# A change to a kernel

A Trainium2 kernel in raw Bass. Each change is traced through the code before it is run; then its result is given, and at the end why.

## The inputs

From the reference program:

~~~python
kernel_name = 'mk_xattn_ffn_d1_seqx_r8_e52e14'
~~~

The reference program's inputs, by name, type and shape:

~~~text
x: float32 [32, 56, 128]
ctx_1024: float32 [32, 1500, 128]
L0_xattn_Wq: float32 [128, 128]
L0_xattn_Wk: float32 [128, 128]
L0_xattn_Wv: float32 [128, 128]
L0_xattn_gru_wih: float32 [384, 128]
L0_xattn_gru_whh: float32 [384, 128]
L0_xattn_gru_bih: float32 [384]
L0_xattn_gru_bhh: float32 [384]
L0_xattn_slot_norm_w: float32 [128]
L0_xattn_input_norm_w: float32 [128]
L0_ffn_router_w: float32 [8, 128]
L0_ffn_w1: float32 [8, 512, 128]
L0_ffn_w2: float32 [8, 128, 512]
~~~

## The kernel

This version passes the check below. Parts that the changes do not touch are left out, as marked.

~~~python
# ... lines 1 to 4 stand in the diff
ACT = mybir.ActivationFunctionType
F32, F16 = mybir.dt.float32, mybir.dt.float16
AX_X = mybir.AxisListType.X
BATCH, SLOTS, D = 32, 56, 128
TOKENS = 1500
TP = 125
CHUNKS = TOKENS // TP
HALF = CHUNKS // 2
HI, LO = 0, 1
# ... lines 14 to 26 stand in the diff
CTILES = 2 * CHUNKS // TILE_TURNS
EXPERTS, HIDDEN = 8, 512
HC = HIDDEN // D
CH = EXPERTS * HC
HRING = 4
PADW = PW + D - ROWS
WTILES = EXPERTS
SCALE = float(D) ** -0.5
CTX_UP, QK_UP, ATTN_UP, W_UP = 64.0, 64.0, 2.0 ** 15, 64.0
EPS_RMS, EPS_ATTN, EPS_LN = 1e-6, 1e-6, 1e-5
DMA = 16
XDMA_ROWS = 112
def slot_attention_moe(nc, x, ctx, wq, wk, wv, wih, whh, bih, bhh, slot_w, input_w, router, w1, w2, out):
    with ExitStack() as stack:
        def sb(name, shape, dt=F32):
            return stack.enter_context(nc.sbuf_tensor(name, shape, dt))
        def psum(name, shape):
            return stack.enter_context(nc.psum_tensor(name, shape, F32))
        def sem(name):
            return stack.enter_context(nc.semaphore(name))
        ctx_raw = sb("ctx_raw", [128, RAW, CHUNKS, D])
        ctx_rows = sb("ctx_rows", [128, PAIR, 2, CHUNKS, D], F16)
        ctx_cols = sb("ctx_cols", [128, PAIR, 2, CHUNKS, D], F16)
        ssq = sb("ssq", [128, 2, CHUNKS])
        ctx_ms = sb("ctx_ms", [128, 2, CHUNKS])
        ctx_rstd = sb("ctx_rstd", [128, 2, CHUNKS])
        soft = sb("soft", [128, 4, CHUNKS, SLOTS])
        attn = sb("attn", [128, 3, 2, CHUNKS, SLOTS], F16)
# ... lines 55 to 66 stand in the diff
        npre = sb("npre", [128, GW])
        cand = sb("cand", [128, GW])
        diff = sb("diff", [128, GW])
        x_in = sb("x_in", [ROWS, RT, D])
        acc = sb("acc", [ROWS, RT, D])
        normed = sb("normed", [ROWS, RT, D])
# ... lines 73 to 77 left out
        ycols16 = sb("ycols16", [128, 2, PW], F16)
        hid32 = sb("hid32", [128, 2, PW])
        hidden = sb("hidden", [128, HRING, 2, PADW], F16)
        w1_t = sb("w1_t", [128, 2, EXPERTS, HIDDEN], F16)
        w2_t = sb("w2_t", [128, 2, EXPERTS, HIDDEN], F16)
        router_raw = sb("router_raw", [EXPERTS, D])
        router_t = sb("router_t", [128, EXPERTS])
        early = soft[:, :, :, :].rearrange("p r c k -> p (r c k)")
# ... lines 86 to 91 left out
        wx_t = sb("wx_t", [128, 3 * D])
        wh_t = sb("wh_t", [128, 3 * D])
        wqk = sb("wqk", [128, D])
        vec_raw = sb("vec_raw", [8, D])
        vec = sb("vec", [128, 8])
        key_scale = sb("key_scale", [128, 1])
        value_scale = sb("value_scale", [128, 1])
        half_rz = sb("half_rz", [128, 2])
        ident = sb("ident", [128, 128])
# ... lines 101 to 107 stand in the diff
        mhalf = sb("mhalf", [128, CHUNKS])
        rank = sb("rank", [ROWS, RT, EXPERTS])
        rs_z = sb("rs_z", [ROWS, RT, EXPERTS])
        rs_e = sb("rs_e", [ROWS, RT, EXPERTS])
        rs_p = sb("rs_p", [ROWS, RT, EXPERTS])
        rs_k = sb("rs_k", [ROWS, RT, EXPERTS])
        rs_1 = sb("rs_1", [ROWS, RT, EXPERTS])
        rs_q = sb("rs_q", [ROWS, RT, EXPERTS])
        rs_m = sb("rs_m", [ROWS, RT])
        mix = sb("mix", [ROWS, RT, EXPERTS])
# ... lines 118 to 123 stand in the diff
        stage_loaded = [sem("stage_loaded0"), sem("stage_loaded1")]
        ctx_loaded = [sem(f"ctx_loaded{r}") for r in range(RAW)]
        x_loaded, out_stored = sem("x_loaded"), sem("out_stored")
        setup_mm, setup_copied = sem("setup_mm"), sem("setup_copied")
        wtile_turned, wtile_copied = sem("wtile_turned"), sem("wtile_copied")
        squared, ssq_ready, ctx_scaled = sem("squared"), sem("ssq_ready"), sem("ctx_scaled")
        rows_hi_ready, rows_ready, ctx_turned = sem("rows_hi_ready"), sem("rows_ready"), sem("ctx_turned")
# ... lines 131 to 141 stand in the diff
        wtile_hi = sem("wtile_hi")
        normed_ready, normed_turned, cols_ready = sem("normed_ready"), sem("normed_turned"), sem("cols_ready")
        logits_ready, router_shift, router_exp = sem("logits_ready"), sem("router_shift"), sem("router_exp")
        up_ready, gelu_ready, hid_hi_ready = sem("up_ready"), sem("gelu_ready"), sem("hid_hi_ready")
        hid_ready, down_ready, mixed = sem("hid_ready"), sem("down_ready"), sem("mixed")
        dve_order, act_order, pool_order = sem("dve_order"), sem("act_order"), sem("pool_order")
        LN_PER = 2
        def nth(i, per, n):
            return i * per + n
        def wait(eng, semaphore, value):
            eng.wait_ge(semaphore, value)
        def wait_reuse(eng, semaphore, i, per, n):
            if n >= 1:
                eng.wait_ge(semaphore, nth(i, per, n))
        class Chain:
            def __init__(self, eng, semaphore):
                self.eng, self.semaphore, self.base, self.count = eng, semaphore, 0, 0
            def enter(self, base):
                self.base, self.count = base, 0
            def link(self, ins):
                self.count += 1
                ins.then_inc(self.semaphore, 1)
                self.eng.wait_ge(self.semaphore, self.base + self.count)
# ... lines 165 to 173 stand in the diff
        def cols_tile(b, t):
            flat = ctx_cols[:, b].rearrange("p h c d -> p (h c d)").bitcast(F32)
            return flat[:, t * BANK:(t + 1) * BANK]
        def batch_of(i, b):
            return i * PAIR + b
        block = stack.enter_context(nc.Block())
        @block.sync
        def _(sp):
            def load_ctx(j, b):
                r = b % RAW
                src = ctx[batch_of(j, b):batch_of(j, b) + 1] if isinstance(j, int) else ctx[bass.ds(batch_of(j, b), 1)]
                src = src.rearrange("o (p c) d -> p (o c) d", c=CHUNKS)
# ... lines 186 to 188 left out
                sp.dma_start(ctx_raw[XDMA_ROWS:TP, r], src[XDMA_ROWS:TP]).then_inc(ctx_loaded[r], DMA)
# ... lines 190 to 238 left out
        def _(pe):
            def turn_ctx(j, b, t):
# ... lines 241 to 247 left out
                bank = upd_ps[:, n % 2, :].bitcast(F16)
                for k in range(TILE_TURNS):
                    part, c = divmod(TILE_TURNS * t + k, CHUNKS)
                    mm = pe.transpose(bank[:, k * D:(k + 1) * D], ctx_rows[:, b, part, c, :], ident16[:, :])
                mm.then_inc(ctx_turned, 1)
            def turn_normed(n):
                wait(pe, normed_ready, n)
                for t in range(RT):
# ... lines 256 to 267 stand in the diff
                    wait(pe, cols_by_dve, nth(i, PAIR, b + 1))
                    wait(pe, cols_by_act, nth(i, 2 * PAIR, 2 * (b + 1)))
                wait_reuse(pe, shift_ready, i, STEPS, s - 1)
                for c in range(CHUNKS):
                    o = (c % HALF) * SLOTS
                    for n, (cp, qp) in enumerate(PRODUCTS):
                        mm = pe.matmul(score_ps[:, 2 * (s % 2) + c // HALF, o:o + SLOTS], ctx_cols[:, b, cp, c, :],
                                       qk[:, g, qp, (b % GROUP) * SLOTS:(b % GROUP + 1) * SLOTS],
                                       start=(n == 0), stop=(n == 2))
                mm.then_inc(scores_ready, 1)
            def update(i, s):
                b, gs = s % PAIR, s // GROUP
                wait(pe, attn_ready, nth(i, STEPS, s + 1))
                if s % GROUP == 0:
                    wait_reuse(pe, upd_normed, i, GSTEPS, gs - 1)
                o = (b % GROUP) * SLOTS
                for c in range(CHUNKS):
                    for n, (cp, ap) in enumerate(PRODUCTS):
                        pe.matmul(upd_ps[:, gs % 2, o:o + SLOTS], ctx_rows[0:TP, b, cp, c, :],
                                  attn[0:TP, s % 3, ap, c, :], start=(c == 0 and n == 0),
                                  stop=(c == CHUNKS - 1 and n == 2))
# ... lines 289 to 309 stand in the diff
                for k, (wp, yp) in enumerate(PRODUCTS):
                    mm = pe.matmul(score_ps[:, n % 2, 0:PW], w1_t[:, wp, e, c * D:(c + 1) * D], ycols16[:, yp, :],
                                   start=(k == 0), stop=(k == 2))
                mm.then_inc(up_ready, 1)
            def down(i, n):
                e, c = divmod(n, HC)
# ... lines 316 to 318 left out
                for t in range(RT):
                    for k, (hp, wp) in enumerate(PRODUCTS):
                        mm = pe.matmul(score_ps[:, 2 + e % 2, t * D:(t + 1) * D],
                                       hidden[:, n % HRING, hp, t * ROWS:t * ROWS + D],
                                       w2_t[:, wp, e, c * D:(c + 1) * D], start=(c == 0 and t == 0 and k == 0),
                                       stop=(c == HC - 1 and k == 2), skip_group_check=True)
                mm.then_inc(down_ready, 1)
            pe.wait_ge(consts_ready, 1)
            pe.wait_ge(vec_loaded, 4 * DMA)
            pe.transpose(gru_ps[:, 0, 0:8], vec_raw[:, :], ident[0:8, 0:8]).then_inc(setup_mm, 1)
# ... lines 329 to 333 left out
            for side in range(2):
                for g in range(3):
                    mm = pe.transpose(score_ps[:, 1 + side, g * D:(g + 1) * D], gru_raw[:, 3 * side + g, :], ident[:, :])
                mm.then_inc(setup_mm, 1)
            pe.wait_ge(router_loaded, DMA)
            pe.transpose(score_ps[:, 3, 0:EXPERTS], router_raw[:, :], ident[0:EXPERTS, 0:EXPERTS]).then_inc(setup_mm, 1)
# ... lines 340 to 343 left out
            for e in range(PREP):
                for t in (2 * e, 2 * e + 1):
                    if t < 2 * WTILES:
                        pe.wait_ge(stage_loaded[t % 2], DMA * (t // 2 + 1))
                        if t >= 4:
                            pe.wait_ge(wtile_copied, t - 3)
                        for c in range(HC):
                            mm = pe.transpose(score_ps[:, t % 4, c * D:(c + 1) * D], stage[:, t % 2, c, :], ident[:, :])
                        mm.then_inc(wtile_turned, 1)
                if e >= 2:
                    for t in range(CTILES):
# ... lines 355 to 373 stand in the diff
                    mm = pe.transpose(gru_ps[0:ROWS, 0, t * D:(t + 1) * D], cols, ident[:, :])
                mm.then_inc(h_turned, 1)
                turn_normed(nth(i, LN_PER, 2))
                wait(pe, cols_ready, nth(i, LN_PER, 2))
                for t in range(RT):
                    mm = pe.matmul(gru_ps[0:ROWS, 0, t * EXPERTS:(t + 1) * EXPERTS],
                                   ycols[:, t * ROWS:(t + 1) * ROWS], router_t[:, :], start=True, stop=True)
                mm.then_inc(logits_ready, 1)
# ... lines 382 to 384 left out
                for n in range(CH + 2):
# ... lines 386 to 389 left out
                    e, c = divmod(n, HC)
                    if more and e >= 2 and c < CTILES and n < CH:
                        turn_ctx(i + 1, e - 2, c)
                    if more and n == 4 * HC + 3:
                        turn_normed(nth(i + 1, LN_PER, 1))
                if more:
                    for b in (PAIR - 2, PAIR - 1):
                        for t in range(CTILES):
                            turn_ctx(i + 1, b, t)
# ... lines 399 to 409 stand in the diff
                    .then_inc(squared, 1)
            def rows_hi(j, b):
                wait(act, ctx_scaled, nth(j, PAIR, b + 1))
                nc.scalar.copy(ctx_rows[0:TP, b, HI], ctx_raw[0:TP, b % RAW]).then_inc(rows_hi_ready, 1)
            def copy_turned(j, b, t):
                wait(act, ctx_turned, nth(j, CTILES * PAIR, CTILES * b + t + 1))
                nc.scalar.copy(cols_tile(b, t), upd_ps[:, (CTILES * b + t) % 2, :]).then_inc(cols_by_act, 1)
# ... lines 417 to 430 stand in the diff
            copy_cols(hflat, 1)
            for e in range(PREP):
                if 1 <= e < PAIR:
                    square_ctx(0, e)
                for t in (2 * e, 2 * e + 1):
                    if t < 2 * WTILES:
                        act.wait_ge(wtile_turned, t + 1)
                        w = w1_t if t < WTILES else w2_t
                        nc.scalar.mul(w[:, HI, t % WTILES, :], score_ps[:, t % 4, :], W_UP).then_inc(wtile_hi, 1)
                if 1 <= e <= PAIR:
                    rows_hi(0, e - 1)
                if e >= 2:
# ... lines 443 to 480 stand in the diff
                wait(act, router_shift, nth(i, 1, 1))
                nc.scalar.activation(rs_e[:], rs_z[:], ACT.Exp).then_inc(router_exp, 1)
                act.preload_act_table(ACT.Gelu)
                for n in range(CH):
                    wait(act, up_ready, nth(i, CH, n + 1))
                    wait_reuse(act, hid_ready, i, CH, n - 1)
                    nc.scalar.activation(hid32[:, n % 2, :], score_ps[:, n % 2, 0:PW], ACT.Gelu, scale=1.0 / W_UP)\
# ... lines 488 to 490 left out
                    nc.scalar.copy(hidden[:, n % HRING, HI, 0:PW], hid32[:, n % 2, :]).then_inc(hid_hi_ready, 1)
                    e, c = divmod(n, HC)
# ... lines 493 to 510 left out
        def _(pool):
            chain = Chain(pool, pool_order)
            GRU_LINKS, CTX_LINKS, LN_LINKS = 2, 2, 1
            PRO = 4 + CTX_LINKS * PAIR + LN_LINKS
            PER = GRU_LINKS * GSTEPS + CTX_LINKS * PAIR + 2 * LN_LINKS
            def scale_ctx(j, b):
                r = b % 2
                wait(pool, ssq_ready, nth(j, PAIR, b + 1))
                chain.link(nc.gpsimd.tensor_tensor(ctx_ms[0:TP, r], ssq[0:TP, r], ssq_eps[0:TP, :], ALU.add))
                chain.link(nc.gpsimd.tensor_tensor(ctx_rstd[0:TP, r], ctx_ms[0:TP, r], mhalf[0:TP, :], ALU.pow))
                rows = ctx_raw[0:TP, b % RAW]
                nc.gpsimd.tensor_tensor(rows, rows, ctx_rstd[0:TP, r].unsqueeze(2).to_broadcast([TP, CHUNKS, D]),
                                        ALU.mult).then_inc(ctx_scaled, 1)
            def rstd_rows(n):
# ... lines 525 to 534 stand in the diff
                nc.gpsimd.memset(rank[:, :, e], float(EXPERTS - e))
            chain.link(nc.gpsimd.memset(mhalf[:, :], -0.5))
            chain.link(nc.gpsimd.tensor_copy(ident16[:, :], ident[:, :]))
            nc.gpsimd.tensor_copy(ones16[:, :], ones[:, :]).then_inc(consts_ready, 1)
            rstd_rows(1)
            for b in range(PAIR):
# ... lines 541 to 565 stand in the diff
                        scale_ctx(i + 1, e)
                        if e == 3:
                            rstd_rows(nth(i + 1, LN_PER, 1))
            with pool.Fori(0, NPAIR - 1) as i:
                body(i, True)
            body(NPAIR - 1, False)
# ... lines 572 to 580 stand in the diff
                nc.vector.tensor_reduce(ssq[0:TP, b % 2], squares(b), AX_X, ALU.add).then_inc(ssq_ready, 1)
            def rows_lo(j, b):
                wait(dve, rows_hi_ready, nth(j, PAIR, b + 1))
                nc.vector.tensor_tensor(ctx_rows[0:TP, b, LO], ctx_raw[0:TP, b % RAW], ctx_rows[0:TP, b, HI],
                                        ALU.subtract).then_inc(rows_ready, 1)
            def copy_turned(j, b):
                wait(dve, ctx_turned, nth(j, CTILES * PAIR, CTILES * b + 1))
                nc.vector.tensor_copy(cols_tile(b, 0), upd_ps[:, (CTILES * b) % 2, :]).then_inc(cols_by_dve, 1)
            def layernorm(src, n):
                for t in range(RT):
                    ins = nc.vector.bn_stats(stats[:, t, :], src[:, t, :])
                chain.link(ins)
                nc.vector.memset(spare[:, :], 0.0)
                for t in range(RT):
                    ins = nc.vector.bn_aggr(mv[:, t, :], stats[:, t, :])
                ins.then_inc(var_ready, 1)
                wait(dve, rstd_ready, n)
                for t in range(RT):
# ... lines 599 to 617 stand in the diff
            dve.wait_ge(setup_mm, 2)
            nc.vector.tensor_scalar(wqk[:, :], score_ps[:, 0, 0:D], vec[:, 6:7], None, ALU.mult).then_inc(setup_copied, 1)
            dve.wait_ge(x_loaded, DMA)
            layernorm(x_in, 1)
            dve.wait_ge(setup_mm, 3)
            nc.vector.tensor_copy(wih_t[:, :], score_ps[:, 1, 0:3 * D]).then_inc(setup_copied, 1)
            dve.wait_ge(setup_mm, 4)
            nc.vector.tensor_copy(wh_t[:, :], score_ps[:, 2, 0:3 * D]).then_inc(setup_copied, 1)
# ... lines 626 to 628 left out
            nc.vector.tensor_scalar(wx_t[:, :], score_ps[:, 0, 0:3 * D], value_scale[:, :], None, ALU.mult)\
                .then_inc(setup_copied, 1)
            for e in range(PREP):
                if e < PAIR:
                    sum_squares(0, e)
                for t in (2 * e, 2 * e + 1):
                    if t < 2 * WTILES:
                        dve.wait_ge(wtile_hi, t + 1)
                        w = w1_t if t < WTILES else w2_t
                        nc.vector.scalar_tensor_tensor(out=w[:, LO, t % WTILES, :], in0=score_ps[:, t % 4, :], scalar=W_UP,
                                                       in1=w[:, HI, t % WTILES, :], op0=ALU.mult, op1=ALU.subtract)\
# ... lines 640 to 644 left out
            def router_weights(i):
                def wide(a):
                    return a.unsqueeze(2).to_broadcast([ROWS, RT, EXPERTS])
                logits = gru_ps[0:ROWS, 0, 0:RT * EXPERTS].rearrange("p (t e) -> p t e", e=EXPERTS)
                wait(dve, logits_ready, nth(i, 1, 1))
                chain.link(nc.vector.tensor_reduce(rs_m[:], logits, AX_X, ALU.max))
                nc.vector.tensor_tensor(rs_z[:], logits, wide(rs_m[:]), ALU.subtract).then_inc(router_shift, 1)
                wait(dve, router_exp, nth(i, 1, 1))
                chain.link(nc.vector.tensor_reduce(rs_m[:], rs_e[:], AX_X, ALU.add))
                chain.link(nc.vector.reciprocal(rs_m[:], rs_m[:]))
                chain.link(nc.vector.tensor_tensor(rs_p[:], rs_e[:], wide(rs_m[:]), ALU.mult))
                def largest(src, dst):
                    chain.link(nc.vector.tensor_reduce(rs_m[:], src[:], AX_X, ALU.max))
                    chain.link(nc.vector.tensor_tensor(rs_k[:], src[:], wide(rs_m[:]), ALU.is_equal))
                    chain.link(nc.vector.tensor_tensor(rs_k[:], rs_k[:], rank[:], ALU.mult))
                    chain.link(nc.vector.tensor_reduce(rs_m[:], rs_k[:], AX_X, ALU.max))
                    chain.link(nc.vector.tensor_tensor(dst[:], rs_k[:], wide(rs_m[:]), ALU.is_equal))
                largest(rs_p, rs_1)
                chain.link(nc.vector.scalar_tensor_tensor(out=rs_q[:], in0=rs_1[:], scalar=-2.0, in1=rs_p[:],
                                                          op0=ALU.mult, op1=ALU.add))
                largest(rs_q, rs_z)
# ... lines 666 to 712 stand in the diff
                                        x_in[:].rearrange("p t d -> p (t d)"), ALU.add).then_inc(x1_ready, 1)
                wait(dve, x1_ready, nth(i, 1, 1))
                layernorm(acc, nth(i, LN_PER, 2))
                wait(dve, cols_ready, nth(i, LN_PER, 2))
                nc.vector.tensor_tensor(ycols16[:, LO, :], ycols[:, :], ycols16[:, HI, :], ALU.subtract)\
                    .then_inc(y_split, 1)
                first, second = router_weights(i)
                chain.link(nc.vector.tensor_tensor(mix[:], first[:], second[:], ALU.add))
                chain.link(nc.vector.scalar_tensor_tensor(out=mix[:], in0=mix[:], scalar=1.0 / W_UP, in1=rs_p[:],
                                                          op0=ALU.mult, op1=ALU.mult))
                for n in range(CH + HC):
                    e, c = divmod(n, HC)
                    if n < CH:
                        wait(dve, hid_hi_ready, nth(i, CH, n + 1))
                        nc.vector.tensor_tensor(hidden[:, n % HRING, LO, 0:PW], hid32[:, n % 2, :],
                                                hidden[:, n % HRING, HI, 0:PW], ALU.subtract).then_inc(hid_ready, 1)
                    if e >= 1 and c == 2:
# ... lines 730 to 732 left out
                        for t in range(RT):
                            ins = nc.vector.scalar_tensor_tensor(
                                out=acc[:, t, :], in0=score_ps[0:ROWS, 2 + (e - 1) % 2, t * D:(t + 1) * D],
                                scalar=mix[:, t, e - 1:e], in1=acc[:, t, :], op0=ALU.mult, op1=ALU.add)
# ... lines 737 to 757 left out
def kernel(**inputs):
    import numpy as _np
    import concourse.bacc as _bacc
    from concourse import mybir as _mybir
    from concourse.bass_utils import run_bass_kernel_spmd as _run
# ... lines 763 to 773 left out
~~~

## The check

Each version is built for the chip and then run in the instruction-level simulator with its race detector on. The run must end, and the outputs must be finite and agree with the reference within bounds. A version can fail by a data race, a semaphore race, a deadlock, NaN or inf, wrong values, a read of memory that it has not written, or a refusal by the build. The simulator fills memory that was never written with NaN and refuses most reads of bytes that still belong to an earlier tile.

## Change 1, to the kernel above

~~~diff
--- before.py
+++ after.py
@@ -1,4 +1,5 @@
 from contextlib import ExitStack
+import numpy as np
 import concourse.bass as bass
 from concourse import mybir
 from concourse.alu_op_type import AluOpType as ALU
@@ -14,13 +15,14 @@
 ITERS = 3
 PAIR = 8
 NPAIR = BATCH // PAIR
-GROUP = PAIR // 2
+GROUP = 2
+NG = PAIR // GROUP
 GW = GROUP * SLOTS
 PW = PAIR * SLOTS
 ROWS = 2 * SLOTS
 RT = PW // ROWS
 STEPS = ITERS * PAIR
-GSTEPS = ITERS * 2
+GSTEPS = ITERS * NG
 RAW = 2
 BANK = 512
 TILE_TURNS = 2 * BANK // D
@@ -55,12 +57,16 @@
         top = sb("top", [128, 2, CHUNKS])
         den = sb("den", [128, 2, CHUNKS])
         rden = sb("rden", [128, 2, CHUNKS])
-        h = sb("h", [128, 2, GW])
+        h = sb("h", [128, NG, GW])
+        q_scaled = sb("q_scaled", [128, GW])
         qk32 = sb("qk32", [128, GW])
-        qk = sb("qk", [128, 2, 2, GW], F16)
+        qk = sb("qk", [128, NG, 2, GW], F16)
         h_sq = sb("h_sq", [128, GW])
-        ln_ms = sb("ln_ms", [128, GW])
-        h_rstd = sb("h_rstd", [128, GW])
+        h_ms = sb("h_ms", [GW, 1])
+        h_rstd = sb("h_rstd", [GW, 1])
+        rstd_diag = sb("rstd_diag", [GW, GW])
+        gh_n = sb("gh_n", [128, GW])
+        z_gate = sb("z_gate", [128, GW])
         inv_sum = sb("inv_sum", [128, GW])
         upd = sb("upd", [128, GW])
         gates = sb("gates", [128, 2 * GW])
@@ -101,7 +107,10 @@
         ones = sb("ones", [128, 128])
         ident16 = sb("ident16", [128, 128], F16)
         ones16 = sb("ones16", [128, 128], F16)
-        eps_col = sb("eps_col", [128, 1])
+        half_col = sb("half_col", [128, 1])
+        h_eps = sb("h_eps", [GW, 1])
+        half_bhn = sb("half_bhn", [128, 1])
+        eps16 = sb("eps16", [1, 2, SLOTS], F16)
         ssq_eps = sb("ssq_eps", [128, CHUNKS])
         var_eps = sb("var_eps", [ROWS, RT])
         spare = sb("spare", [128, 1])
@@ -118,6 +127,7 @@
         score_ps = psum("score_ps", [128, 4, 512])
         upd_ps = psum("upd_ps", [128, 2, 512])
         gru_ps = psum("gru_ps", [128, 2, 512])
+        Q_COLS, RSTD_COLS, SSQ_COL = slice(0, GW), slice(GW, 2 * GW), slice(2 * GW, 2 * GW + 1)
         consts_ready = sem("consts_ready")
         wq_loaded, wk_loaded, wv_loaded = sem("wq_loaded"), sem("wk_loaded"), sem("wv_loaded")
         vec_loaded, gruw_loaded, router_loaded = sem("vec_loaded"), sem("gruw_loaded"), sem("router_loaded")
@@ -131,11 +141,17 @@
         cols_by_dve, cols_by_act = sem("cols_by_dve"), sem("cols_by_act")
         scores_ready, max_ready, shift_ready = sem("scores_ready"), sem("max_ready"), sem("shift_ready")
         exp_ready, den_ready, rden_ready = sem("exp_ready"), sem("den_ready"), sem("rden_ready")
+        den_scaled, inv_ready = sem("den_scaled"), sem("inv_ready")
         soft_ready, attn_hi_ready, attn_ready = sem("soft_ready"), sem("attn_hi_ready"), sem("attn_ready")
         upd_ready, upd_normed = sem("upd_ready"), sem("upd_normed")
         gates_mm, gates_tanh, npre_ready = sem("gates_mm"), sem("gates_tanh"), sem("npre_ready")
         cand_ready, h_ready = sem("cand_ready"), sem("h_ready")
-        h_squared, q_mm, h_rstd_ready, qk_ready = sem("h_squared"), sem("q_mm"), sem("h_rstd_ready"), sem("qk_ready")
+        h_squared, ssq_mm = sem("h_squared"), sem("ssq_mm")
+        h_ms_ready, h_rstd_ready = sem("h_ms_ready"), sem("h_rstd_ready")
+        diag_ready, rstd_spread = sem("diag_ready"), sem("rstd_spread")
+        q_mm, q_ready = sem("q_mm"), sem("q_ready")
+        qk32_ready, qk_hi_ready, qk_ready = sem("qk32_ready"), sem("qk_hi_ready"), sem("qk_ready")
+        ghn_mm, ghn_ready, z_ready = sem("ghn_mm"), sem("ghn_ready"), sem("z_ready")
         h_turned, x1_ready, var_ready, rstd_ready = sem("h_turned"), sem("x1_ready"), sem("var_ready"), sem("rstd_ready")
         pads_ready = sem("pads_ready")
         y_hi_ready, y_split = sem("y_hi_ready"), sem("y_split")
@@ -165,9 +181,17 @@
         PRODUCTS = ((HI, HI), (HI, LO), (LO, HI))
         LAG = 3
         PREP = PAIR + 2
-        def update_at(n):
+        ROUNDS = STEPS + LAG + GROUP
+        def gates_at(n):
             gs, rest = divmod(n - LAG - GROUP, GROUP)
-            return gs if gs >= 0 and rest == 0 else None
+            return gs if 0 <= gs < GSTEPS and rest == 0 else None
+        def slots_at(n):
+            return gates_at(n - 1)
+        def squares_at(n):
+            m, rest = divmod(n + 2, GROUP)
+            return m if n >= 0 and rest == 0 and m < GSTEPS else None
+        def queries_at(n):
+            return squares_at(n - 1)
         def squares(b):
             return ctx_cols[0:TP, b].rearrange("p h c d -> p (h c d)").bitcast(F32)\
                 .rearrange("p (c d) -> p c d", c=CHUNKS)
@@ -256,12 +280,18 @@
                     mm = pe.transpose(gru_ps[:, 1, t * ROWS:(t + 1) * ROWS], normed[:, t, :],
                                       ident[0:ROWS, 0:ROWS])
                 mm.then_inc(normed_turned, 1)
-            def queries(i, n, g):
-                wait(pe, h_squared, nth(i, GSTEPS, n + 1))
-                pe.matmul(gru_ps[:, 0, 0:GW], ones[:, :], h_sq[:, :], start=True, stop=True)
-                pe.matmul(gru_ps[:, 0, GW:2 * GW], wqk[:, :], h[:, g, :], start=True, stop=True).then_inc(q_mm, 1)
+            def queries(i, m):
+                g = m % NG
+                wait(pe, h_squared, nth(i, GSTEPS, m + 1))
+                pe.matmul(gru_ps[0:GW, 1, SSQ_COL], h_sq[:, :], ones[:, 0:1], start=True, stop=True)\
+                    .then_inc(ssq_mm, 1)
+                pe.matmul(gru_ps[:, 1, Q_COLS], wqk[:, :], h[:, g, :], start=True, stop=True).then_inc(q_mm, 1)
+            def spread_rstd(i, m):
+                wait(pe, diag_ready, nth(i, GSTEPS, m + 1))
+                pe.matmul(gru_ps[:, 1, RSTD_COLS], ones[0:GW, :], rstd_diag[:, :], start=True, stop=True)\
+                    .then_inc(rstd_spread, 1)
             def scores(i, s):
-                b, g = s % PAIR, (s % PAIR) // GROUP
+                b, g = s % PAIR, (s // GROUP) % NG
                 if s % GROUP == 0:
                     wait(pe, qk_ready, nth(i, GSTEPS, s // GROUP + 1))
                 if s < PAIR:
@@ -289,21 +319,24 @@
                 for c in range(CHUNKS):
                     for ap in (HI, LO):
                         mm = pe.matmul(upd_ps[:, gs % 2, GW + o:GW + o + SLOTS], ones16[0:TP, :],
-                                       attn[0:TP, s % 3, ap, c, :], start=(c == 0 and ap == HI),
-                                       stop=(c == CHUNKS - 1 and ap == LO))
+                                       attn[0:TP, s % 3, ap, c, :], start=(c == 0 and ap == HI), stop=False)
+                for part in (HI, LO):
+                    mm = pe.matmul(upd_ps[:, gs % 2, GW + o:GW + o + SLOTS], ones16[0:1, :], eps16[0:1, part, :],
+                                   start=False, stop=(part == LO))
                 mm.then_inc(upd_ready, 1)
-            def gate_products(i, gs):
-                g = gs % 2
+            GATE_COLS = [slice(k * GW, (k + 1) * GW) for k in range(4)]
+            def gates_of_slots(i, gs):
+                for part in range(3):
+                    cols = GATE_COLS[part if part < 2 else 3]
+                    mm = pe.matmul(gru_ps[:, 0, cols], wh_t[:, part * D:(part + 1) * D], h[:, gs % NG, :],
+                                   start=(part == 0), stop=(part == 2), skip_group_check=True)
+                mm.then_inc(ghn_mm, 1)
+            def gates_of_updates(i, gs):
                 wait(pe, upd_normed, nth(i, GSTEPS, gs + 1))
-                for part in range(2):
-                    o = part * GW
-                    pe.matmul(gru_ps[:, 0, o:o + GW], wx_t[:, part * D:(part + 1) * D], upd[:, :],
-                              start=True, stop=False)
-                    pe.matmul(gru_ps[:, 0, o:o + GW], wh_t[:, part * D:(part + 1) * D], h[:, g, :],
-                              start=False, stop=True)
-                pe.matmul(gru_ps[:, 1, 0:GW], wx_t[:, 2 * D:3 * D], upd[:, :], start=True, stop=True)
-                pe.matmul(gru_ps[:, 1, GW:2 * GW], wh_t[:, 2 * D:3 * D], h[:, g, :],
-                          start=True, stop=True).then_inc(gates_mm, 1)
+                for part in range(3):
+                    mm = pe.matmul(gru_ps[:, 0, GATE_COLS[part]], wx_t[:, part * D:(part + 1) * D], upd[:, :],
+                                   start=False, stop=True, skip_group_check=True)
+                mm.then_inc(gates_mm, 1)
             def up(i, n):
                 e, c = divmod(n, HC)
                 wait_reuse(pe, gelu_ready, i, CH, n - 1)
@@ -355,19 +388,24 @@
                         turn_ctx(0, e - 2, t)
             def body(i, more):
                 wait(pe, cols_ready, nth(i, LN_PER, 1))
-                queries(i, 0, 0)
-                wait(pe, qk_ready, nth(i, GSTEPS, 1))
-                queries(i, 1, 1)
-                for n in range(STEPS + GROUP):
-                    gs = update_at(n)
+                queries(i, 0)
+                spread_rstd(i, 0)
+                for n in range(ROUNDS):
+                    gs, m = gates_at(n), queries_at(n)
                     if n < STEPS:
                         scores(i, n)
                     if gs is not None:
-                        gate_products(i, gs)
+                        if gs >= 1:
+                            wait(pe, h_ready, nth(i, GSTEPS, gs))
+                        gates_of_slots(i, gs)
+                    if m is not None:
+                        spread_rstd(i, m)
+                    if gs is not None:
+                        gates_of_updates(i, gs)
                     if LAG <= n < STEPS + LAG:
                         update(i, n - LAG)
-                    if gs is not None and gs < GSTEPS - 2:
-                        queries(i, gs + 2, gs % 2)
+                    if squares_at(n) is not None:
+                        queries(i, squares_at(n))
                 wait(pe, h_ready, nth(i, GSTEPS, GSTEPS))
                 for t in range(RT):
                     cols = h[:, :, :].rearrange("p g w -> p (g w)")[:, t * ROWS:(t + 1) * ROWS]
@@ -399,11 +437,9 @@
             with pe.Fori(0, NPAIR - 1) as i:
                 body(i, True)
             body(NPAIR - 1, False)
-        LN_EXP, TANH = "natural_log_exp_and_others", "exp_and_others"
+        EXP_TANH = "exp_and_others"
         @block.scalar
         def _(act):
-            chain = Chain(act, act_order)
-            PER = GSTEPS
             def square_ctx(j, b):
                 wait(act, ctx_loaded[b % RAW], nth(j, 2 * DMA * (PAIR // RAW), 2 * DMA * (b // RAW + 1)))
                 nc.scalar.activation(squares(b), ctx_raw[0:TP, b % RAW], ACT.Square, scale=1.0 / CTX_UP)\
@@ -417,14 +453,23 @@
             def copy_cols(dst, n):
                 wait(act, normed_turned, n)
                 nc.scalar.copy(dst, gru_ps[:, 1, 0:PW]).then_inc(cols_ready, 1)
-            def square_h(i, n, g):
-                nc.scalar.activation(h_sq[:, :], h[:, g, :], ACT.Square).then_inc(h_squared, 1)
-            def rstd_h(i, n):
-                wait(act, q_mm, nth(i, GSTEPS, n + 1))
-                chain.link(nc.scalar.activation(ln_ms[:, :], gru_ps[:, 0, 0:GW], ACT.Ln,
-                                                bias=eps_col[:, :], scale=1.0 / D))
-                nc.scalar.activation(h_rstd[:, :], ln_ms[:, :], ACT.Exp, scale=-0.5).then_inc(h_rstd_ready, 1)
-            act.preload_act_table_set(LN_EXP)
+            def square_h(i, m):
+                if m >= NG:
+                    wait(act, h_ready, nth(i, GSTEPS, m - NG + 1))
+                wait_reuse(act, ssq_mm, i, GSTEPS, m)
+                nc.scalar.activation(h_sq[:, :], h[:, m % NG, :], ACT.Square).then_inc(h_squared, 1)
+            def sum_of_squares(i, m):
+                wait(act, ssq_mm, nth(i, GSTEPS, m + 1))
+                nc.scalar.activation(h_ms[:, :], gru_ps[0:GW, 1, SSQ_COL], ACT.Identity, bias=h_eps[:, :], scale=1.0)\
+                    .then_inc(h_ms_ready, 1)
+            def scale_q(i, m):
+                wait(act, q_mm, nth(i, GSTEPS, m + 1))
+                nc.scalar.activation(q_scaled[:, :], gru_ps[:, 1, Q_COLS], ACT.Copy, scale=key_scale[:, :])\
+                    .then_inc(q_ready, 1)
+            def qk_hi(i, m):
+                wait(act, qk32_ready, nth(i, GSTEPS, m + 1))
+                nc.scalar.copy(qk[:, m % NG, HI, :], qk32[:, :]).then_inc(qk_hi_ready, 1)
+            act.preload_act_table_set(EXP_TANH)
             act.wait_ge(pads_ready, 1)
             hflat = h[:, :, :].rearrange("p g w -> p (g w)")
             square_ctx(0, 0)
@@ -443,38 +488,45 @@
                     for t in (1, 2):
                         copy_turned(0, e - 2, t)
             def body(i, more):
-                chain.enter(i * PER)
-                act.preload_act_table_set(LN_EXP)
+                act.preload_act_table_set(EXP_TANH)
                 wait(act, cols_ready, nth(i, LN_PER, 1))
-                for g in range(2):
-                    square_h(i, g, g)
-                    rstd_h(i, g)
-                for n in range(STEPS + GROUP):
-                    gs = update_at(n)
-                    if n < STEPS:
-                        wait(act, shift_ready, nth(i, STEPS, n + 1))
-                        nc.scalar.activation(soft[0:TP, n % 4], soft[0:TP, n % 4], ACT.Exp, scale=1.0 / QK_UP)\
-                            .then_inc(exp_ready, 1)
+                square_h(i, 0)
+                sum_of_squares(i, 0)
+                scale_q(i, 0)
+                qk_hi(i, 0)
+                for n in range(ROUNDS):
+                    gs, done = gates_at(n), slots_at(n)
+                    if done is not None:
+                        wait(act, npre_ready, nth(i, GSTEPS, done + 1))
+                        nc.scalar.activation(cand[:, :], npre[:, :], ACT.Tanh, bias=vec[:, 2:3])\
+                            .then_inc(cand_ready, 1)
+                    if queries_at(n) is not None:
+                        sum_of_squares(i, queries_at(n))
+                        scale_q(i, queries_at(n))
+                        qk_hi(i, queries_at(n))
                     if 2 <= n < STEPS + 2:
                         s = n - 2
                         wait(act, soft_ready, nth(i, STEPS, s + 1))
                         wait_reuse(act, upd_ready, i, STEPS, s - 2)
                         nc.scalar.copy(attn[0:TP, s % 3, HI], soft[0:TP, s % 4]).then_inc(attn_hi_ready, 1)
+                    if n < STEPS:
+                        wait(act, shift_ready, nth(i, STEPS, n + 1))
+                        nc.scalar.activation(soft[0:TP, n % 4], soft[0:TP, n % 4], ACT.Exp, scale=1.0 / QK_UP)\
+                            .then_inc(exp_ready, 1)
                     if gs is not None:
-                        act.preload_act_table_set(TANH)
+                        wait(act, ghn_mm, nth(i, GSTEPS, gs + 1))
+                        nc.scalar.activation(gh_n[:, :], gru_ps[:, 0, 3 * GW:4 * GW], ACT.Identity,
+                                             bias=half_bhn[:, :], scale=0.5).then_inc(ghn_ready, 1)
                         wait(act, gates_mm, nth(i, GSTEPS, gs + 1))
                         for part in range(2):
                             nc.scalar.activation(gates[:, part * GW:(part + 1) * GW],
                                                  gru_ps[:, 0, part * GW:(part + 1) * GW], ACT.Tanh,
                                                  bias=half_rz[:, part:part + 1], scale=0.5).then_inc(gates_tanh, 1)
-                        wait(act, npre_ready, nth(i, GSTEPS, gs + 1))
-                        nc.scalar.activation(cand[:, :], npre[:, :], ACT.Tanh, bias=vec[:, 2:3])\
-                            .then_inc(cand_ready, 1)
-                        act.preload_act_table_set(LN_EXP)
-                        if gs < GSTEPS - 2:
-                            wait(act, h_ready, nth(i, GSTEPS, gs + 1))
-                            square_h(i, gs + 2, gs % 2)
-                            rstd_h(i, gs + 2)
+                        wait(act, gates_tanh, nth(i, 2 * GSTEPS, 2 * gs + 2))
+                        nc.scalar.activation(z_gate[:, :], gates[:, GW:2 * GW], ACT.Identity, bias=half_col[:, :],
+                                             scale=0.5).then_inc(z_ready, 1)
+                    if squares_at(n) is not None:
+                        square_h(i, squares_at(n))
                 wait(act, normed_turned, nth(i, LN_PER, 2))
                 nc.scalar.copy(ycols16[:, HI, :], gru_ps[:, 1, 0:PW]).then_inc(y_hi_ready, 1)
                 copy_cols(ycols[:, :], nth(i, LN_PER, 2))
@@ -525,10 +577,17 @@
                 wait(pool, var_ready, n)
                 chain.link(nc.gpsimd.tensor_tensor(row_var[:, :], mv[:, :, 1], var_eps[:, :], ALU.add))
                 nc.gpsimd.tensor_tensor(row_rstd[:, :], row_var[:, :], mhalf[0:ROWS, 0:RT], ALU.pow).then_inc(rstd_ready, 1)
+            def rstd_h(i, m):
+                wait(pool, h_ms_ready, nth(i, GSTEPS, m + 1))
+                nc.gpsimd.tensor_tensor(h_rstd[:, :], h_ms[:, :], mhalf[0:GW, 0:1], ALU.pow).then_inc(h_rstd_ready, 1)
             chain.link(nc.gpsimd.memset(ones[:, :], 1.0))
             chain.link(nc.gpsimd.affine_select(out=ident[:, :], in_=ones[:, :], compare_op=ALU.is_equal, fill=0.0,
                                                base=0, pattern=[[-1, 128]], channel_multiplier=1))
-            nc.gpsimd.memset(eps_col[:, :], EPS_RMS)
+            nc.gpsimd.memset(half_col[:, :], 0.5)
+            nc.gpsimd.memset(h_eps[:, :], D * EPS_RMS)
+            eps_hi = float(np.float16(EPS_ATTN * ATTN_UP))
+            nc.gpsimd.memset(eps16[:, HI, :], eps_hi)
+            nc.gpsimd.memset(eps16[:, LO, :], EPS_ATTN * ATTN_UP - eps_hi)
             nc.gpsimd.memset(ssq_eps[:, :], D * EPS_RMS / CTX_UP ** 2)
             nc.gpsimd.memset(var_eps[:, :], EPS_LN)
             for e in range(EXPERTS):
@@ -541,25 +600,29 @@
                 scale_ctx(0, b)
             def body(i, more):
                 chain.enter(PRO + i * PER)
-                for n in range(STEPS + GROUP):
-                    gs = update_at(n)
+                rstd_h(i, 0)
+                for n in range(ROUNDS):
+                    done = slots_at(n)
+                    if queries_at(n) is not None:
+                        rstd_h(i, queries_at(n))
+                    if done is not None:
+                        hg = h[:, done % NG, :]
+                        wait(pool, cand_ready, nth(i, GSTEPS, done + 1))
+                        wait(pool, z_ready, nth(i, GSTEPS, done + 1))
+                        chain.link(nc.gpsimd.tensor_tensor(diff[:, :], hg, cand[:, :], ALU.subtract))
+                        chain.link(nc.gpsimd.tensor_tensor(diff[:, :], diff[:, :], z_gate[:, :], ALU.mult))
+                        nc.gpsimd.tensor_tensor(hg, diff[:, :], cand[:, :], ALU.add).then_inc(h_ready, 1)
+                    if 2 <= n < STEPS + 2:
+                        s = n - 2
+                        wait(pool, attn_hi_ready, nth(i, STEPS, s + 1))
+                        nc.gpsimd.tensor_tensor(attn[0:TP, s % 3, LO], soft[0:TP, s % 4], attn[0:TP, s % 3, HI],
+                                                ALU.subtract).then_inc(attn_ready, 1)
                     if 1 <= n <= STEPS:
                         s = n - 1
                         wait(pool, rden_ready, nth(i, STEPS, s + 1))
                         a = soft[0:TP, s % 4]
                         nc.gpsimd.tensor_tensor(a, a, rden[0:TP, s % 2].unsqueeze(2).to_broadcast([TP, CHUNKS, SLOTS]),
                                                 ALU.mult).then_inc(soft_ready, 1)
-                    if 2 <= n < STEPS + 2:
-                        s = n - 2
-                        wait(pool, attn_hi_ready, nth(i, STEPS, s + 1))
-                        nc.gpsimd.tensor_tensor(attn[0:TP, s % 3, LO], soft[0:TP, s % 4], attn[0:TP, s % 3, HI],
-                                                ALU.subtract).then_inc(attn_ready, 1)
-                    if gs is not None:
-                        hg, z = h[:, gs % 2, :], gates[:, GW:2 * GW]
-                        wait(pool, cand_ready, nth(i, GSTEPS, gs + 1))
-                        chain.link(nc.gpsimd.tensor_tensor(diff[:, :], hg, cand[:, :], ALU.subtract))
-                        chain.link(nc.gpsimd.tensor_tensor(diff[:, :], diff[:, :], z, ALU.mult))
-                        nc.gpsimd.tensor_tensor(hg, diff[:, :], cand[:, :], ALU.add).then_inc(h_ready, 1)
                 rstd_rows(nth(i, LN_PER, 2))
                 if more:
                     for e in range(EXPERTS):
@@ -572,9 +635,9 @@
         @block.vector
         def _(dve):
             chain = Chain(dve, dve_order)
-            LN_LINKS, GRU_LINKS, QK_LINKS, ROUTER_LINKS = 1, 4, 2, 17
+            LN_LINKS, GRU_LINKS, ROUTER_LINKS = 1, 1, 17
             PRO = 2 + LN_LINKS
-            PER = 2 * LN_LINKS + (GRU_LINKS + QK_LINKS) * GSTEPS + STEPS + ROUTER_LINKS
+            PER = 2 * LN_LINKS + GRU_LINKS * GSTEPS + ROUTER_LINKS
             def sum_squares(j, b):
                 wait(dve, squared, nth(j, PAIR, b + 1))
                 wait_reuse(dve, ctx_scaled, j, PAIR, b - 1)
@@ -599,19 +662,27 @@
                     ins = nc.vector.tensor_scalar(normed[:, t, :], src[:, t, :], mv[:, t, 0:1], row_rstd[:, t:t + 1],
                                                   ALU.subtract, ALU.mult)
                 ins.then_inc(normed_ready, 1)
-            def make_qk(i, n, g):
-                wait(dve, h_rstd_ready, nth(i, GSTEPS, n + 1))
-                chain.link(nc.vector.scalar_tensor_tensor(out=qk32[:, :], in0=gru_ps[:, 0, GW:2 * GW],
-                                                          scalar=key_scale[:, :], in1=h_rstd[:, :],
-                                                          op0=ALU.mult, op1=ALU.mult))
-                chain.link(nc.vector.tensor_copy(qk[:, g, HI, :], qk32[:, :]))
-                nc.vector.tensor_tensor(qk[:, g, LO, :], qk32[:, :], qk[:, g, HI, :], ALU.subtract).then_inc(qk_ready, 1)
+            def place_rstd(i, m):
+                wait(dve, h_rstd_ready, nth(i, GSTEPS, m + 1))
+                wait_reuse(dve, rstd_spread, i, GSTEPS, m)
+                nc.vector.tensor_scalar(rstd_diag[:, :], ident[0:GW, 0:GW], h_rstd[:, :], None, ALU.mult)\
+                    .then_inc(diag_ready, 1)
+            def scale_qk(i, m):
+                wait(dve, q_ready, nth(i, GSTEPS, m + 1))
+                wait(dve, rstd_spread, nth(i, GSTEPS, m + 1))
+                nc.vector.tensor_tensor(qk32[:, :], gru_ps[:, 1, RSTD_COLS], q_scaled[:, :], ALU.mult)\
+                    .then_inc(qk32_ready, 1)
+            def qk_lo(i, m):
+                wait(dve, qk_hi_ready, nth(i, GSTEPS, m + 1))
+                nc.vector.tensor_tensor(qk[:, m % NG, LO, :], qk32[:, :], qk[:, m % NG, HI, :], ALU.subtract)\
+                    .then_inc(qk_ready, 1)
             nc.vector.memset(ctx_rows[96:128].rearrange("p b h c d -> p (b h c d)"), 0.0).then_inc(pads_ready, 1)
             nc.vector.memset(hidden[:, :, :, PW:PADW], 0.0)
             dve.sem_inc(out_stored, DMA)
             dve.wait_ge(setup_mm, 1)
             chain.link(nc.vector.tensor_copy(vec[:, :], gru_ps[:, 0, 0:8]))
-            nc.vector.tensor_scalar(key_scale[:, :], vec[:, 7:8], SCALE * D ** 0.5 * QK_UP / CTX_UP, None, ALU.mult)
+            nc.vector.tensor_scalar(key_scale[:, :], vec[:, 7:8], SCALE * D * QK_UP / CTX_UP, None, ALU.mult)
+            nc.vector.tensor_scalar(half_bhn[:, :], vec[:, 5:6], 0.5, None, ALU.mult)
             nc.vector.tensor_scalar(value_scale[:, :], vec[:, 7:8], D ** 0.5 / CTX_UP, None, ALU.mult)
             chain.link(nc.vector.tensor_tensor(half_rz[:, :], vec[:, 0:2], vec[:, 3:5], ALU.add))
             nc.vector.tensor_scalar(half_rz[:, :], half_rz[:, :], 0.5, None, ALU.mult).then_inc(setup_copied, 1)
@@ -666,47 +737,56 @@
                 return rs_1, rs_z
             def body(i, more):
                 chain.enter(PRO + i * PER)
-                for g in range(2):
-                    make_qk(i, g, g)
-                for n in range(STEPS + GROUP):
-                    gs = update_at(n)
-                    if gs is not None:
-                        wait(dve, upd_ready, nth(i, STEPS, GROUP * (gs + 1)))
-                        chain.link(nc.vector.tensor_scalar(inv_sum[:, :], upd_ps[:, gs % 2, GW:2 * GW],
-                                                           EPS_ATTN * ATTN_UP, None, ALU.add))
-                        chain.link(nc.vector.reciprocal(inv_sum[:, :], inv_sum[:, :]))
-                        nc.vector.tensor_tensor(upd[:, :], upd_ps[:, gs % 2, 0:GW], inv_sum[:, :], ALU.mult)\
-                            .then_inc(upd_normed, 1)
+                place_rstd(i, 0)
+                scale_qk(i, 0)
+                qk_lo(i, 0)
+                for n in range(ROUNDS):
+                    gs, m = gates_at(n), queries_at(n)
+                    s = n - 1
+                    if 0 <= s < STEPS:
+                        wait(dve, exp_ready, nth(i, STEPS, s + 1))
+                        nc.vector.tensor_reduce(den[0:TP, s % 2], soft[0:TP, s % 4], AX_X, ALU.add).then_inc(den_ready, 1)
                     if n < STEPS:
                         banks = score_ps[0:TP, 2 * (n % 2):2 * (n % 2) + 2, 0:HALF * SLOTS]\
                             .rearrange("p h (c k) -> p h c k", k=SLOTS)
                         wait(dve, scores_ready, nth(i, STEPS, n + 1))
                         nc.vector.tensor_reduce(top[0:TP, n % 2], banks, AX_X, ALU.max).then_inc(max_ready, 1)
+                    if 0 <= s < STEPS:
+                        wait(dve, den_ready, nth(i, STEPS, s + 1))
+                        nc.vector.tensor_scalar(den[0:TP, s % 2], den[0:TP, s % 2], 1.0 / ATTN_UP, None, ALU.mult)\
+                            .then_inc(den_scaled, 1)
+                    if m is not None:
+                        place_rstd(i, m)
+                    if gs is not None:
+                        wait(dve, upd_ready, nth(i, STEPS, GROUP * (gs + 1)))
+                        nc.vector.reciprocal(inv_sum[:, :], upd_ps[:, gs % 2, GW:2 * GW]).then_inc(inv_ready, 1)
+                    if n < STEPS:
                         wait(dve, max_ready, nth(i, STEPS, n + 1))
                         wait_reuse(dve, attn_ready, i, STEPS, n - 3)
                         tops = top[0:TP, n % 2].rearrange("p (h c) -> p h c", h=2).unsqueeze(3)\
                             .to_broadcast([TP, 2, HALF, SLOTS])
                         nc.vector.tensor_tensor(soft[0:TP, n % 4].rearrange("p (h c) k -> p h c k", h=2), banks,
                                                 tops, ALU.subtract).then_inc(shift_ready, 1)
-                    if 1 <= n <= STEPS:
-                        s = n - 1
-                        wait(dve, exp_ready, nth(i, STEPS, s + 1))
-                        nc.vector.tensor_reduce(den[0:TP, s % 2], soft[0:TP, s % 4], AX_X, ALU.add).then_inc(den_ready, 1)
-                        wait(dve, den_ready, nth(i, STEPS, s + 1))
-                        chain.link(nc.vector.tensor_scalar(den[0:TP, s % 2], den[0:TP, s % 2], 1.0 / ATTN_UP, None,
-                                                           ALU.mult))
+                    if gs is not None:
+                        wait(dve, inv_ready, nth(i, GSTEPS, gs + 1))
+                        nc.vector.tensor_tensor(upd[:, :], upd_ps[:, gs % 2, 0:GW], inv_sum[:, :], ALU.mult)\
+                            .then_inc(upd_normed, 1)
+                    if m is not None:
+                        scale_qk(i, m)
+                    if 0 <= s < STEPS:
+                        wait(dve, den_scaled, nth(i, STEPS, s + 1))
                         wait_reuse(dve, soft_ready, i, STEPS, s - 1)
                         nc.vector.reciprocal(rden[0:TP, s % 2], den[0:TP, s % 2]).then_inc(rden_ready, 1)
+                    if m is not None:
+                        qk_lo(i, m)
                     if gs is not None:
-                        wait(dve, gates_tanh, nth(i, 2 * GSTEPS, 2 * gs + 2))
-                        chain.link(nc.vector.tensor_scalar(gates[:, :], gates[:, :], 0.5, 0.5, ALU.mult, ALU.add))
+                        wait(dve, ghn_ready, nth(i, GSTEPS, gs + 1))
+                        wait(dve, gates_tanh, nth(i, 2 * GSTEPS, 2 * gs + 1))
                         chain.link(nc.vector.scalar_tensor_tensor(
-                            out=npre[:, :], in0=gru_ps[:, 1, GW:2 * GW], scalar=vec[:, 5:6], in1=gates[:, 0:GW],
+                            out=npre[:, :], in0=gates[:, 0:GW], scalar=1.0, in1=gh_n[:, :],
                             op0=ALU.add, op1=ALU.mult))
-                        nc.vector.tensor_tensor(npre[:, :], gru_ps[:, 1, 0:GW], npre[:, :], ALU.add)\
+                        nc.vector.tensor_tensor(npre[:, :], gru_ps[:, 0, 2 * GW:3 * GW], npre[:, :], ALU.add)\
                             .then_inc(npre_ready, 1)
-                        if gs < GSTEPS - 2:
-                            make_qk(i, gs + 2, gs % 2)
                 wait(dve, h_turned, nth(i, 1, 1))
                 wait(dve, out_stored, nth(i, DMA, DMA))
                 nc.vector.tensor_tensor(acc[:].rearrange("p t d -> p (t d)"), gru_ps[0:ROWS, 0, 0:RT * D],
~~~

### Trace

1. Hunks in order.
 - Constants: `GROUP = 2`, `NG = 4`, GW = 112, PW = 448, GSTEPS = 12, STEPS = 24, ROUNDS = 29.
 - Buffers: `h`, `qk` hold NG groups; new `q_scaled`, `h_ms`, `h_rstd [GW,1]`, `rstd_diag`, `gh_n`, `z_gate`, `half_col`, `h_eps`, `half_bhn`, `eps16`; `eps_col`, `ln_ms` go.
 - PSUM: gru_ps bank 1 holds Q 0:112, RSTD 112:224, SSQ 224. Bank 0 holds four gate column blocks, 448 columns.
 - Semaphores: new ones for each small stage. Schedule functions are rewritten.
 - PE: split queries, `spread_rstd`, eps inside the sum, gates in two halves.
 - ACT: one table set, no Ln, new stages.
 - Pool: `rstd_h`, reordered rounds. DVE: new order, new PER.

2. Schedule by hand. `gates_at`: n=5→0, 7→1, 27→11. `slots_at`: 6→0, 28→11. `squares_at`: 0→1, 2→2, 6→4, 20→11. `queries_at`: 1→1, 7→4, 21→11; n=0 calls `squares_at(-1)`, None. m=0 stands before the loop. Each of the twelve values occurs once, so the totals of 12 per pass hold.

3. Does a query see the new slots? m=4 squares h group 0 at round 6 after `wait(act, h_ready, ... m - NG + 1)` = 1. Pool's gs=0 write is also in round 6 and needs `cand`, which ACT issues earlier in that round. `scores(8)` needs qk_ready 5, from DVE round 7. The dependence is right.

4. Deadlock in a middle trip, n=7 (gs=1, m=4). PE does scores(7), waits h_ready 1 (Pool round 6), gates_of_slots, then diag_ready 5. DVE needs exp_ready 7 (ACT round 6), scores 8, then h_rstd_ready 5, which needs ACT's `sum_of_squares(4)` on queries(4) from PE round 6. Upd_ready 4 came from update(3), round 6. `scale_qk` needs rstd_spread, which PE gives before it waits for upd_normed. ACT's qk_hi needs qk32, then attn_hi(5) needs soft_ready 6 (Pool round 6). No cycle appears. Last, n=28: cand, h_ready 12; PE's final wait is met.

5. Chain counts. Pool: 2·12 + 2·8 + 2 = 42 against body links 24 + 16 + 2. DVE: prologue vec, half_rz, layernorm = 3. Body: one link per gate gives 12, router 15 plus mix 2 = 17, layernorms 2. Constants agree.

6. Arithmetic. h_rstd is (sum + D·eps)^-0.5, so rstd/√D, and key_scale gains √D. gh_n = 0.5(hn + b), `(gates + 1) * gh_n` is r·(hn + b). z = 0.5·tanh + 0.5. The eps term is 0.032768 split into fp16 hi and lo, added once by a K=1 matmul. Values agree.

7. Written bits, bank 0. Part 0 of gates_of_slots has start=True and clears the bank; parts 1 and 2 overwrite (cols 1, 3). gates_of_updates then adds on cols 0, 1 and overwrites col block 2, whose bits are clear. In upd_ps the eps matmul adds onto columns the ones16 group just set. Per the Trainium skill's PSUM page a start clears bits, not data, so slot 0's finished columns survive slot 1's start.

8. Buffer reuse. h_rstd and h_ms: queries(m) follows spread_rstd(m-1), which waited for diag_ready. rstd_diag: `wait_reuse(dve, rstd_spread...)`. q_scaled: square_h(m) follows qk_hi(m-1) on ACT. qk32: scale_qk(m) waits for rstd_spread, and PE's spread_rstd(m) follows scores(2(m-1)), which waited for qk_ready m. qk slot m%4: queries(m) follows scores of m-4 on PE. gh_n, z_gate, npre, cand: PE's h_ready wait covers gs-1. upd: upd_ready 2(gs+1) comes after PE's gates_of_updates(gs-1). soft[n%4]: attn_ready n-3 covers step n-4. All byte-level reuses are ordered.

9. New constants: half_col, h_eps, eps16 are written by Pool before the instruction that raises consts_ready, and PE waits for that; ACT follows through wtile_turned. key_scale and half_bhn precede setup_copied's increment. Operands: Pool touches only SBUF; ACT and DVE take at most one PSUM tensor each. Legal as printed.

10. Now banks rather than bytes. In `queries` the first matmul writes bank 1 and does `.then_inc(ssq_mm, 1)`; the second, `gru_ps[:, 1, Q_COLS]`, follows with no wait. ACT's `sum_of_squares` waits only ssq_mm, then reads `gru_ps[0:GW, 1, SSQ_COL]`. What orders that read against the q matmul? Nothing: q_mm is awaited only afterwards, in scale_q. Both touch bank 1, quadrants 0 to 3. The Trainium skill's PSUM page says a TensorE write and a ScalarE read of one bank and quadrant at once raise a collision, even at disjoint columns.

11. Timing of that pair at m=0: ACT is parked at ssq_mm when PE starts the fp32 q matmul of 112 columns. Overlap is likely on every query.

12. The same pattern in bank 0: `mm.then_inc(ghn_mm, 1)` frees ACT to read `gru_ps[:, 0, 3 * GW:4 * GW]`, while gates_of_updates waits only upd_normed (and PE's own diag work) before it writes bank 0. No line makes PE wait for ghn_ready. If upd_normed is already there, they meet.

13. A third and a fourth. PE's spread_rstd(m) depends on ACT's sum_of_squares, not on scale_q, which reads Q_COLS of the same bank. DVE waits `2 * gs + 1` of gates_tanh and reads `gru_ps[:, 0, 2 * GW:3 * GW]` while ACT's second Tanh may still read bank 0; between them stands one linked DVE operation. The removed code awaited `2 * gs + 2` and read the other bank, and raised q_mm only after both matmuls.

14. Other banks: score_ps pairs alternate by parity, and upd_ps gs%2 is rewritten only behind upd_normed. No conflict there.

15. Weighing. Schedule, counts, values, bits and byte-level ordering all close. What remains open is unordered access by two engines to one PSUM bank, at four places, met first at queries(0) against sum_of_squares(0). Whether the detector judges by bank or by bytes decides; the check names bank conflicts among data races. The forecast is a PSUM bank conflict, with a pass as the real alternative if only overlapping bytes are flagged.

Verdict before the run: it fails with a data race (chance of passing: 42 in 100).

### Result

The version failed with a data race.

~~~text
PsumBankConflict: PSUM bank conflict (core 0): Activation READ(gru_ps) and the earlier PE WRITE(gru_ps) both use PSUM bank 7, partitions 0-31, and nothing orders them: the earlier instruction is PE instruction #272 and engine Activation is only synchronized with PE instructions through #271.
Prior Instruction I-605 :  PE Matmult out=[dt.float32@gru_ps_set+512:[[1024, 128], [1, 112]]] in=[dt.float32@h_set:[[448, 128], [1, 112]], dt.float32@wqk_set:[[128, 128], [1, 128]]] start_tensor_calc=True stop_tensor_calc=True tile_size=(128, 128) tile_position=(0, 0)  update:S[q_mm]++1
Current Instruction I-7493 : ACT Activation wait:S[ssq_mm]>=R[Activation_tmp_7490] out=[dt.float32@h_ms_set:[[1, 112], [1, 1]]] in=[dt.float32@gru_ps_set+736:[[1024, 112], [1, 1]], dt.float32@h_eps_set:[[1, 112], [1, 1]], 1, 0] func=ActivationFunctionType.Identity  update:S[h_ms_ready]++1
~~~

## Trying a fix

Step 10 found it: PE #272 is the `q_mm` matmul into bank 7, while Activation's read at offset 736 waited `ssq_mm`, synchronized only through #271. Steps 12 and 13 name three more gaps; the patch closes all four with waits on `q_mm`, `q_ready`, `ghn_ready` and the second `gates_tanh`.

~~~diff
--- before.py
+++ after.py
@@ -289,4 +289,5 @@
             def spread_rstd(i, m):
                 wait(pe, diag_ready, nth(i, GSTEPS, m + 1))
+                wait(pe, q_ready, nth(i, GSTEPS, m + 1))
                 pe.matmul(gru_ps[:, 1, RSTD_COLS], ones[0:GW, :], rstd_diag[:, :], start=True, stop=True)\
                     .then_inc(rstd_spread, 1)
@@ -334,4 +335,5 @@
             def gates_of_updates(i, gs):
                 wait(pe, upd_normed, nth(i, GSTEPS, gs + 1))
+                wait(pe, ghn_ready, nth(i, GSTEPS, gs + 1))
                 for part in range(3):
                     mm = pe.matmul(gru_ps[:, 0, GATE_COLS[part]], wx_t[:, part * D:(part + 1) * D], upd[:, :],
@@ -460,5 +462,5 @@
                 nc.scalar.activation(h_sq[:, :], h[:, m % NG, :], ACT.Square).then_inc(h_squared, 1)
             def sum_of_squares(i, m):
-                wait(act, ssq_mm, nth(i, GSTEPS, m + 1))
+                wait(act, q_mm, nth(i, GSTEPS, m + 1))
                 nc.scalar.activation(h_ms[:, :], gru_ps[0:GW, 1, SSQ_COL], ACT.Identity, bias=h_eps[:, :], scale=1.0)\
                     .then_inc(h_ms_ready, 1)
@@ -782,5 +784,5 @@
                     if gs is not None:
                         wait(dve, ghn_ready, nth(i, GSTEPS, gs + 1))
-                        wait(dve, gates_tanh, nth(i, 2 * GSTEPS, 2 * gs + 1))
+                        wait(dve, gates_tanh, nth(i, 2 * GSTEPS, 2 * gs + 2))
                         chain.link(nc.vector.scalar_tensor_tensor(
                             out=npre[:, :], in0=gates[:, 0:GW], scalar=1.0, in1=gh_n[:, :],
~~~

Both query matmuls now precede the first bank read, and each later access by another engine follows the reads before it. Every awaited count is raised once per query or gate step, twice for `gates_tanh`, by Activation or PE alone. No cycle appears: `spread_rstd` precedes the `ghn_ready` wait, so `qk_hi` can finish. The remaining risk is a fault further on that this first stop hid, such as another bank pair or values out of bounds. A pass is likely. Chance of passing: 83 in 100.

The patched version passed the check.

The run confirms that bank 1 and bank 0 of `gru_ps` are now ordered as the check demands; the patched version was not run on a chip. The patch cures the fault. It gives up the overlap of `sum_of_squares` with the second query matmul, and the like at three later places; these overlaps in one bank were the fault. At the `gates_tanh` place it also holds back the first DVE operation, which reads only `gates` and `gh_n` in SBUF and could have kept the earlier count. Issuing the `Q_COLS` matmul first would also have served the first place. The four hunks were tested together, so none is proven alone.

## Why change 1 failed

Two engines must not use one PSUM bank and quadrant at once, even at disjoint columns: the Trainium skill's page "PSUM — Partial Sum Buffer" states it. Before the change the only increment of `queries` stood on its second matmul, and ACT waited for it. Matmuls complete in program order, as the skill's TensorE page states, so that one count covered both.

On a chip. Harm comes whenever the two overlap: the PSUM page reports an error and mostly wrong reads for a TensorE write beside a ScalarE read.

The trace in hindsight. The forecast before the first run was right, and step 10 decided it. One clause is false: step 15 says that the check names bank conflicts among data races, but the check as printed names only "a data race". The result settles the doubt of that step: the detector judges by bank, not by bytes. Step 11's "Overlap is likely" is a guess, and step 9 leans partly on left-out setup waits. The message does not print the pass or m, but its number agrees with step 15: the printed setup issues 264 PE transposes and `scores(0)` another 36 matmuls, so #272, with `h_set` at no offset, fits only queries(0) of the first pass. The failing run stopped before it could report the further conflicts of steps 12 and 13. Both steps hold by the code, and the patched version orders those places too.

To carry over. When a change lets an engine start sooner, by a semaphore on an earlier instruction or by a lower count, check every access of another engine to the same PSUM bank and quadrant for a line that orders the two, even at disjoint columns and even when both only read.
